# A change to a kernel

A Trainium2 kernel in raw Bass. Each change is traced through the code before it is run; then its result is given, and at the end why.

## The inputs

The reference program's inputs, by name, type and shape:

~~~text
x: float32 [32, 64, 256]
ctx_2048: float32 [32, 64, 256]
mask_BxS2_bf1: bool [32, 64]
L0_attn_wq: float32 [256, 256]
L0_attn_bq: float32 [256]
L0_attn_wk: float32 [256, 256]
L0_attn_bk: float32 [256]
L0_attn_wv: float32 [256, 256]
L0_attn_bv: float32 [256]
L0_attn_wo: float32 [256, 256]
L0_attn_bo: float32 [256]
L0_xattn_Wq: float32 [256, 256]
L0_xattn_Wk: float32 [256, 64]
L0_xattn_Wv: float32 [256, 64]
L0_xattn_Wo: float32 [256, 256]
L0_ffn_gate_w: float32 [8, 256]
L0_ffn_w_gate: float32 [8, 256, 176]
L0_ffn_w_up: float32 [8, 256, 176]
L0_ffn_w_down: float32 [8, 176, 256]
L0_ffn_shgate_w: float32 [256]
L0_ffn_shw_gate: float32 [256, 352]
L0_ffn_shw_up: float32 [256, 352]
L0_ffn_shw_down: float32 [352, 256]
~~~

## The kernel

This version passes the check below. Parts that the changes do not touch are left out, as marked.

~~~python
from contextlib import ExitStack
import numpy as np
import concourse.bass as bass
from concourse import mybir
F32 = mybir.dt.float32
U32 = mybir.dt.uint32
I32 = mybir.dt.int32
U8 = mybir.dt.uint8
BF16 = mybir.dt.bfloat16
F32R = mybir.dt.float32r
ALU = mybir.AluOpType
ACT = mybir.ActivationFunctionType
AX = mybir.AxisListType
P = 128
B, S, D = 32, 64, 256
TILES = B * S // P
KC = D // P
HEADS, DH = 16, 16
GROUPS = 4
SEQS = P // S
HALF = HEADS // 2
NE, H = 8, 176
HC = H // 2
HS = 352
HS_LAST = HS - 2 * P
ROUTE = NE + 1
SLOT_TILES = 2 * TILES + NE - 1
SPARE = SLOT_TILES * P + 2
REGION = B * S + P
ZERO_ROW = NE * REGION
ROW = D + 5
BATCHES = ((0, 12), (12, 4))
DRAIN_SHARED = 3
EARLY_SHARED = 10
PAIRS = TILES // 2
CHOICE_PARTS = {"nmx": 1, "prec": 1, "prob": NE, "is_top": NE, "top_e": 1, "sum": 1, "w_second": 1}
CHOICE_COLS = sum(CHOICE_PARTS.values())
W_GU = 0
W_DOWN = W_GU + NE * KC * 2 * H
W_SHGATE = W_DOWN + NE * 2 * D
W_SHUP = W_SHGATE + KC * HS
W_SHDOWN = W_SHUP + KC * HS
W_END = W_SHDOWN + 3 * D
FIRST_SPLIT = 1
W_PARTS = 14
WARM_UP = 7
W_PART = -(-W_END // (2 * W_PARTS)) * 2
W_ALL = W_PART * W_PARTS
STEADY = range(6, TILES - 2)
LN_EPS = 1e-5
DEN_EPS = 1e-8
BIG = float(np.finfo(np.float32).max)
def wait(eng, sem, count):
    if isinstance(count, int) and count <= 0:
        return
    eng.wait_ge(sem, count)
def has(t, ahead):
    return not isinstance(t, int) or 0 <= t + ahead < TILES
def splits(t):
    return not isinstance(t, int) or 0 <= t - FIRST_SPLIT < W_PARTS
def attention_iterations(eng, body, last, before_0, before_1):
    for t in range(-1, STEADY.start):
# ... lines 63 to 77 left out
def build(nc, a, out):
    with ExitStack() as ctx:
        def sb(name, shape, dt=F32):
            return ctx.enter_context(nc.sbuf_tensor(name, shape, dt))
        def sem(name):
            return ctx.enter_context(nc.semaphore(name))
# ... lines 84 to 137 left out
        with ExitStack() as projections:
            def sb_proj(name, shape, dt=F32):
                return projections.enter_context(nc.sbuf_tensor(name, shape, dt))
# ... lines 141 to 171 left out
        with ExitStack() as attention:
            def sb_attn(name, shape, dt=F32):
                return attention.enter_context(nc.sbuf_tensor(name, shape, dt))
# ... lines 175 to 221 left out
        xs_d = nc.dram_tensor("xs_rows", (ZERO_ROW + P, ROW), F32).ap()
        y_d = nc.dram_tensor("y_rows", (SPARE + 2 * B * S, D), F32).ap()
        ps = ctx.enter_context(nc.psum_tensor("ps", [P, 8, 512], F32))
        A0, A1, A2, A3, B0, B1, B2, B3 = range(8)
        TX, GT, UP, HT, DN, LG = 0, 1, 3, 5, 6, 7
        RANKS = (A0, LG)
        choice_of_batch = (ps[:, A2, :], choice1)
        EX, EG, EH, ED = 0, 2, 4, 6
        names = """x_first x_second x_rest w_kv b_kv w_q w_cross const_in ident_in heads_in mask_in ctx_in0 ctx_in1 w_out consts_v consts_p early_exp
            ln1_st ln1_mv ln1_ve ln1_rs ln1_done xn1T_mm xn1T_ready kv_mm q_mm k1_ready ke_ready kf_ready
            v_ready q1_ready qe_ready qf_ready kvs_mm kvs_ready numden_mm den_ready rden_ready o_ready oT_mm oT_ready
            attn_mm xbo_ready x1_ready
            ln2_st ln2_mv ln2_ve ln2_rs ln2_done xn2T_mm xn2T_ready ckv_mm q2_mm kbd_ready vbd_ready q2T_ready
            scores_mm bias_ready sc_ready smax_ready sub_ready exp_ready rsum_ready o2_ready o2T_mm
            prT_mm prT_ready pv_mm o2T_ready xo_mm x2_ready
# ... lines 237 to 246 left out
        sm = {n: sem(n) for n in names.split()}
# ... lines 248 to 252 left out
        W_OUT, W_CROSS, W_MASK, W_CONST = 2, 4, 3 + SEQS, 11
# ... lines 254 to 346 left out
        def _(pool):
            nc.gpsimd.memset(neg_half[:, :], -0.5).then_inc(sm["consts_p"], 1)
            nc.gpsimd.memset(eps[:, :], LN_EPS).then_inc(sm["consts_p"], 1)
            pool.wait_ge(sm["consts_p"], 2)
            def rstd(mv, ve, rs, mv_sem, ve_sem, rs_sem, n):
                pool.wait_ge(mv_sem, n)
                nc.gpsimd.tensor_tensor(ve, mv, eps[:, :], ALU.add).then_inc(ve_sem, 1)
                pool.wait_ge(ve_sem, n)
                nc.gpsimd.tensor_tensor(rs, ve, neg_half[:, :], ALU.pow).then_inc(rs_sem, 1)
            def rstd1(t):
                wait(pool, sm["ln1_done"], t)
                rstd(mv1[:, 1:2], st1[:, 0:1], rs1[:, :], sm["ln1_mv"], sm["ln1_ve"], sm["ln1_rs"], t + 1)
            def rstd2(t):
                wait(pool, sm["ln2_done"], t)
                rstd(mv2[:, 1:2], st2[:, 0:1], rs2[:, :], sm["ln2_mv"], sm["ln2_ve"], sm["ln2_rs"], t + 1)
            def rstd3(t):
                wait(pool, sm["ln3_rs"], t)
                rstd(mv3[:, 1:2], ve3[:, :], rs3[:, bass.ds(t, 1)], sm["ln3_mv"], sm["ln3_ve"], sm["ln3_rs"], t + 1)
                pool.wait_ge(sm["neg_mean_ready"], t + 1)
                pool.wait_ge(sm["ln3_rs"], t + 1)
                nc.gpsimd.tensor_tensor(nb3[:, bass.ds(t, 1)], neg_mean3[:, :], rs3[:, bass.ds(t, 1)], ALU.mult).then_inc(sm["ln3_nb"], 1)
            def add_bo(t):
                pool.wait_ge(sm["ln1_done"], t + 1)
                xt = x_all[:, bass.ds(t, 1), :].rearrange("p t d -> p (t d)")
                nc.gpsimd.tensor_tensor(xt, xt, bo[:, :], ALU.add).then_inc(sm["xbo_ready"], 1)
            def score_bias(t):
                wait(pool, sm["sc_ready"], t)
                ko = spread(key_off[:, bass.ds(t, 1), :], 1, HEADS)
                nc.gpsimd.tensor_tensor(bias_t[:, :].rearrange("p (h k) -> p h k", h=HEADS),
                                        alibi[:, :].rearrange("p (h k) -> p h k", h=HEADS), ko,
                                        ALU.add).then_inc(sm["bias_ready"], 1)
            def subtract_max(t):
                pool.wait_ge(sm["smax_ready"], t + 1)
                v = sc[:, :].rearrange("p (h k) -> p h k", h=HEADS)
                nc.gpsimd.tensor_tensor(v, v, spread(smax[:, :].rearrange("p (h o) -> p h o", o=1), 2, S),
                                        ALU.subtract).then_inc(sm["sub_ready"], 1)
            def split_low(c, half):
                pool.wait_ge(sm["w_hi_ready"], c + 1)
                cols = bass.ds(c * W_PART, W_PART)
                nc.gpsimd.tensor_tensor(w_lo[:, cols], w_stage[:, half, :], w_hi[:, cols].bitcast(F32),
                                        ALU.subtract).then_inc(sm["w_lo_ready"], 1)
            def row_ids():
                pool.wait_ge(sm["const_in"], 16 * W_CONST)
                nc.gpsimd.tensor_copy(x_send[:, :, D:D + 1].rearrange("p t o -> p (t o)"), out_rows[:, :]).then_inc(sm["ids_ready"], 1)
                nc.gpsimd.memset(x_send[:, :, D + 2:D + 3], 1.0).then_inc(sm["ids_ready"], 1)
            def send(t, b):
                pool.wait_ge(sm["pos_ready"], b + 1)
                pool.wait_ge(sm["fields_ready"], b + 1)
                pool.wait_ge(sm["ids_ready"], 2)
                pool.wait_ge(sm["row_ready"], t + 1)
                for r in range(2):
                    nc.gpsimd.indirect_dma_start(
                        out=xs_d[:, :], out_offset=bass.IndirectOffsetOnAxis(ap=pos[:, t, r:r + 1], axis=0),
                        in_=x_send[:, t, :], in_offset=None).then_inc(sm["sent"], 16)
            def body(t, q):
                if has(t, -2):
                    subtract_max(t - 2)
                if has(t, 0):
                    add_bo(t)
                if has(t, -1):
                    score_bias(t - 1)
                if has(t, -3):
                    rstd3(t - 3)
                if has(t, 0):
                    rstd2(t)
                if has(t, 2):
                    rstd1(t + 2)
                if splits(t):
                    split_low(t - FIRST_SPLIT, 1 - q)
            nc.gpsimd.memset(zeros[:, :], 0.0).then_inc(sm["zeros_ready"], 1)
            rstd1(0)
            def before_0():
                pool.wait_ge(sm["w_out"], 16 * W_OUT)
            def before_1():
                pool.wait_ge(sm["mask_in"], 16 * W_MASK)
                pool.wait_ge(sm["consts_v"], 11)
                row_ids()
            attention_iterations(pool, body, TILES, before_0, before_1)
            subtract_max(TILES - 2)
            score_bias(TILES - 1)
            rstd3(TILES - 3)
            send(0, 0)
            send(1, 0)
            subtract_max(TILES - 1)
            rstd3(TILES - 2)
            send(2, 0)
            send(3, 0)
            rstd3(TILES - 1)
            for b, (t0, n) in enumerate(BATCHES):
                for t in range(max(t0, 4), t0 + n):
                    send(t, b)
            def scatter_out(i, q):
                pool.wait_ge(sm["out_row_ready"], i + 1)
                pool.wait_ge(sm["e_y_ready"], i + 1)
                alone(pool, sm["pool_passed"])
                nc.gpsimd.indirect_dma_start(
                    out=y_d[:, :], out_offset=bass.IndirectOffsetOnAxis(ap=out_row[:, i:i + 1], axis=0),
                    in_=e_y[:, q, :], in_offset=None).then_inc(sm[f"ys_out{q}"], 16)
            for i in range(SLOT_TILES):
                scatter_out(i, i % 4)
            def sum_y(k):
                pool.wait_ge(sm[f"y_in{k}"], 16)
                nc.gpsimd.tensor_tensor(yg[:, k, :, 0, :], yg[:, k, :, 0, :], yg[:, k, :, 1, :], ALU.add).then_inc(sm["ysum_ready"], 1)
            for k in range(PAIRS):
                sum_y(k)
        @block.tensor
        def _(pe):
            T = nc.tensor
            def transpose_x(t):
                pe.wait_ge(sm["ln1_done"], t + 1)
                wait(pe, sm["xn2T_ready"], t - 1)
                for k in range(KC):
                    mm = T.transpose(ps[:, A0, k * P:(k + 1) * P], xn1[:, k * P:(k + 1) * P], ident[:, :])
                mm.then_inc(sm["xn1T_mm"], 1)
            def project_kv(t):
                pe.wait_ge(sm["xn1T_ready"], t + 1)
                if isinstance(t, int) and t == 0:
                    pe.wait_ge(sm["w_kv"], 16 * KC)
                for k in range(KC):
                    mm = T.matmul(ps[:, A2, :], xn1T[:, k, :], wkv[:, k, :], start=(k == 0), stop=(k == KC - 1))
                mm.then_inc(sm["kv_mm"], 1)
            def project_q(t):
                if isinstance(t, int) and t == 0:
                    pe.wait_ge(sm["w_q"], 16)
                for c in range(KC):
                    for k in range(KC):
                        mm = T.matmul(ps[:, A0, (KC + c) * P:(KC + c + 1) * P], wq[:, k, c * P:(c + 1) * P], xn1T[:, k, :],
                                      start=(k == 0), stop=(k == KC - 1))
                mm.then_inc(sm["q_mm"], 1)
            def key_value(t):
                pe.wait_ge(sm["kf_ready"], t + 1)
                pe.wait_ge(sm["v_ready"], t + 1)
                wait(pe, sm["x1_ready"], t)
                alone(pe, sm["pe_passed"])
                for s in range(SEQS):
                    rows = slice(s * S, (s + 1) * S)
                    for c in range(2):
                        for j in range(4):
                            g = c * 4 + j
                            mm = T.matmul(ps[32 * j:32 * j + 32, (A2, A1)[s], c * 33:c * 33 + 33],
                                          kf[rows, g * 32:g * 32 + 32], vo[rows, g, :], start=True, stop=True)
                mm.then_inc(sm["kvs_mm"], 1)
            def query_kv(t):
                pe.wait_ge(sm["kvs_ready"], t + 1)
                pe.wait_ge(sm["qf_ready"], t + 1)
                for c in range(2):
                    for s in range(SEQS):
                        mm = T.matmul(ps[s * S:(s + 1) * S, A1, c * (P + HALF):(c + 1) * (P + HALF)],
                                      qf[:, c, s * S:(s + 1) * S], kv_bd[:, s, c, :], start=True, stop=True)
                mm.then_inc(sm["numden_mm"], 1)
            def transpose_o(t):
                pe.wait_ge(sm["o_ready"], t + 1)
                for k in range(KC):
                    mm = T.transpose(ps[:, A1, k * P:(k + 1) * P], o[:, k * P:(k + 1) * P], ident[:, :])
                mm.then_inc(sm["oT_mm"], 1)
            def project_attn(t):
                pe.wait_ge(sm["oT_ready"], t + 1)
                for k in range(KC):
                    mm = T.matmul(ps[:, A1, 0:D], oT[:, k, :], wo[:, k, :], start=(k == 0), stop=(k == KC - 1))
                mm.then_inc(sm["attn_mm"], 1)
            def transpose_x2(t):
                pe.wait_ge(sm["q1_ready"], 2 * (t + 2 if has(t, 1) else t + 1))
                pe.wait_ge(sm["ln2_done"], t + 1)
                for k in range(KC):
                    mm = T.transpose(ps[:, A0, k * P:(k + 1) * P], xn2[:, k * P:(k + 1) * P], ident[:, :])
                mm.then_inc(sm["xn2T_mm"], 1)
            def project_ctx(t, q):
                pe.wait_ge(sm[f"ctx_in{q}"], 8 * (t - q) + 16)
                wait(pe, sm["sc_ready"], t)
                for k in range(KC):
                    T.matmul(ps[:, B2, 0:P], xwk[:, k, :], ctxT[:, q, k, :], start=(k == 0), stop=(k == KC - 1))
                for s in range(SEQS):
                    for r in range(2):
                        for k in range(KC):
                            mm = T.matmul(ps[r * S:(r + 1) * S, B2, 256 + s * S:256 + (s + 1) * S],
                                          ctxT[:, q, k, s * S:(s + 1) * S], xwv[:, k, :],
                                          start=(k == 0), stop=(k == KC - 1))
                mm.then_inc(sm["ckv_mm"], 1)
            def project_q2(t):
                pe.wait_ge(sm["xn2T_ready"], t + 1)
                wait(pe, sm["xn3T_ready"], t - 2)
                for c in range(KC):
                    for k in range(KC):
                        mm = T.matmul(ps[:, B3, c * P:(c + 1) * P], xwq[:, k, c * P:(c + 1) * P], xn2T[:, k, :],
                                      start=(k == 0), stop=(k == KC - 1))
                mm.then_inc(sm["q2_mm"], 1)
            def scores(t, c):
                if c == 0:
                    pe.wait_ge(sm["q2T_ready"], t + 1)
                    pe.wait_ge(sm["kbd_ready"], t + 1)
                    pe.wait_ge(sm["vbd_ready"], t + 1)
                    wait(pe, sm["prT_ready"], 2 * t)
                    wait(pe, sm["logits_ready"], t - 2)
                    alone(pe, sm["pe_passed"])
                for j in range(4):
                    q = slice(32 * j, 32 * j + 32)
                    for s in range(SEQS):
                        mm = T.matmul(ps[s * S:(s + 1) * S, B0 + j, c * P:(c + 1) * P],
                                      q2T[q, c, s * S:(s + 1) * S], k_bd[q, :, s * S:(s + 1) * S],
                                      start=True, stop=True)
                if c == 1:
                    mm.then_inc(sm["scores_mm"], 1)
            def transpose_probs(t):
                pe.wait_ge(sm["exp_ready"], t + 1)
                for b in range(8):
                    mm = T.transpose(ps[:, B0 + b // 4, (b % 4) * P:(b % 4 + 1) * P], sc[:, b * P:(b + 1) * P],
                                     ident[:, :])
                mm.then_inc(sm["prT_mm"], 1)
# ... lines 555 to 567 left out
            def transpose_o2(t):
                pe.wait_ge(sm["o2_ready"], t + 1)
                for k in range(KC):
                    mm = T.transpose(ps[:, A3, k * P:(k + 1) * P], o2[:, k * P:(k + 1) * P], ident[:, :])
                mm.then_inc(sm["o2T_mm"], 1)
# ... lines 573 to 577 left out
            def transpose_x3(t):
                pe.wait_ge(sm["ln3_done"], t + 1)
                pe.wait_ge(sm["sc_ready"], min(t + 3, TILES) if isinstance(t, int) else t + 3)
                for k in range(KC):
                    mm = T.transpose(ps[:, B3, k * P:(k + 1) * P], xn3[:, k * P:(k + 1) * P], ident[:, :])
                mm.then_inc(sm["xT_mm"], 1)
            def router(t):
                pe.wait_ge(sm["xn3T_ready"], t + 1)
                if isinstance(t, int):
                    wait(pe, sm["logits_ready"], t)
                pe.wait_ge(sm["vbd_ready"], min(t + 4, TILES) if isinstance(t, int) else t + 4)
                for k in range(KC):
                    mm = T.matmul(ps[:, B2, 0:ROUTE], xn3T[:, k, :], w_route[:, k, :], start=(k == 0), stop=(k == KC - 1))
                mm.then_inc(sm["route_mm"], 1)
            def ranks(b):
                t0, n = BATCHES[b]
                bank = RANKS[b]
                hots = slice(t0 * NE, (t0 + n) * NE)
                pe.wait_ge(sm["hotb_ready"], b + 1)
                for r in range(2):
                    T.matmul(ps[:, bank, 0:n * NE], before_b[:, :], hot_b[:, r, hots], start=(r == 0), stop=(r == 1))
                for r in range(2):
                    mm = T.matmul(ps[:, bank, n * NE:2 * n * NE], ones_b[:, :], hot_b[:, r, hots], start=(r == 0), stop=(r == 1))
                mm.then_inc(sm["rank_mm"], 1)
            def keep_warm(bank, n):
                for _ in range(n):
                    T.matmul(ps[:, bank, 0:D], zeros[:, 0:P], zeros[:, 0:D], start=True, stop=True)
            def fill_warm(t, n):
                if isinstance(t, int) and t < 2:
                    keep_warm(A3, n)
            def body(t, q):
                if has(t, -4):
                    transpose_x3(t - 4)
                if has(t, -1):
                    fill_warm(t, 2)
                if has(t, -1):
                    project_ctx(t - 1, 1 - q)
                if has(t, 0):
                    query_kv(t)
                if has(t, 1):
                    transpose_x(t + 1)
                if has(t, -1):
                    project_q2(t - 1)
                if has(t, 0):
                    fill_warm(t, 1)
                    transpose_o(t)
                if has(t, 1):
                    project_kv(t + 1)
                if has(t, -4):
                    router(t - 4)
                if has(t, -2):
                    transpose_probs(t - 2)
                if has(t, 0):
                    project_attn(t)
                if has(t, 1):
                    project_q(t + 1)
                if has(t, -2):
                    probs_values(t - 2, q)
                if has(t, -1):
                    scores(t - 1, 0)
                if has(t, -2):
                    transpose_o2(t - 2)
                if has(t, -1):
                    scores(t - 1, 1)
                if has(t, 1):
                    key_value(t + 1)
                fill_warm(t, 2)
                if has(t, 1) and not has(t, 0):
                    fill_warm(t, 4)
                if has(t, 0):
                    transpose_x2(t)
                if has(t, -2):
                    project_cross(t - 2)
            def before_0():
                pe.wait_ge(sm["w_out"], 16 * W_OUT)
            def before_1():
                pe.wait_ge(sm["w_cross"], 16 * W_CROSS)
                pe.wait_ge(sm["const_in"], 16 * W_CONST)
                pe.wait_ge(sm["consts_v"], 11)
            pe.wait_ge(sm["zeros_ready"], 1)
            keep_warm(B3, WARM_UP)
            pe.wait_ge(sm["ident_in"], 16)
            attention_iterations(pe, body, TILES, before_0, before_1)
            def product(out_ap, hi, lo, rows, cols, first, last):
                for lhs, rhs, st, en in ((hi, w_hi, first, False), (hi, w_lo, False, False), (lo, w_hi, False, last)):
                    mm = T.matmul(out_ap, lhs, rhs[rows, cols], start=st, stop=en)
                return mm
            def transpose_sx(t):
                pe.wait_ge(sm["row_ready"], t + 1)
                wait(pe, sm["s_xl_ready"], t)
                wait(pe, sm["s_hl_ready"], min(t, DRAIN_SHARED))
                for k in range(KC):
# ... lines 670 to 716 left out
            probs_values(14, 0)
            scores(15, 0)
            scores(15, 1)
            pe.wait_ge(sm["pos_ready"], 1)
            transpose_sh(0, 0, A0)
# ... lines 722 to 811 left out
                    pe.wait_ge(sm["pos_ready"], 2)
                if 1 <= i <= SLOT_TILES:
                    transpose_h(i - 1, 1 - p)
                if i + 2 < SLOT_TILES:
                    transpose_slots(i + 2, (i + 2) % 4)
                if i >= SLOT_TILES - 1:
                    pe.wait_ge(sm["e_xl_ready"], SLOT_TILES)
                    transpose_sx(late + 1)
                if i > SLOT_TILES:
                    transpose_sh(late - 1, (late - 1) % 2)
                if 2 <= i <= SLOT_TILES:
                    expert_down(i - 2, p, expert[i - 2])
            pe.wait_ge(sm["e_y_ready"], SLOT_TILES)
            for t in range(EARLY_SHARED + 2, TILES + 2):
                if t < TILES:
                    shared_gate_up(t, t % 2)
                if t + 1 < TILES:
                    transpose_sx(t + 1)
                if t - 1 < TILES:
                    transpose_sh(t - 1, (t - 1) % 2)
                shared_down(t - 2, t % 2)
        @block.scalar
        def _(act):
            A = nc.scalar
            def k_exp(t):
                act.wait_ge(sm["k1_ready"], t + 1)
                wait(act, sm["kf_ready"], t)
                A.activation(ke[:, :], k1[:, :], ACT.Exp, bias=minus_one[:, :]).then_inc(sm["ke_ready"], 1)
            def q_exp(t):
                act.wait_ge(sm["q_mm"], t + 1)
                if isinstance(t, int) and t == 0:
                    act.wait_ge(sm["consts_v"], 4)
                wait(act, sm["qf_ready"], t)
                for c in range(KC):
                    A.activation(q1[:, c, :], ps[:, A0, (KC + c) * P:(KC + c + 1) * P], ACT.Identity,
                                 bias=bq1[:, c:c + 1]).then_inc(sm["q1_ready"], 1)
                act.wait_ge(sm["q1_ready"], 2 * (t + 1))
                A.activation(qe[:, :, :], q1[:, :, :], ACT.Exp, bias=minus_one[:, :]).then_inc(sm["qe_ready"], 1)
            def copy_xn2T(t):
                act.wait_ge(sm["xn2T_mm"], t + 1)
                wait(act, sm["q2_mm"], t)
                A.activation(xn2T[:, :, :].rearrange("p c t -> p (c t)"), ps[:, A0, 0:D], ACT.Copy).then_inc(sm["xn2T_ready"], 1)
            def copy_prT(t):
                act.wait_ge(sm["prT_mm"], t + 1)
                wait(act, sm["pv_mm"], t)
                for b in range(2):
                    A.activation(prT[:, 4 * b:4 * b + 4, :].rearrange("p c t -> p (c t)"), ps[:, B0 + b, :],
                                 ACT.Copy).then_inc(sm["prT_ready"], 1)
            def scale_q2(t):
                act.wait_ge(sm["q2_mm"], t + 1)
                wait(act, sm["scores_mm"], t)
                A.activation(q2T[:, :, :].rearrange("p c t -> p (c t)"), ps[:, B3, 0:D], ACT.Copy,
                             scale=DH ** -0.5).then_inc(sm["q2T_ready"], 1)
            def copy_oT(t):
                act.wait_ge(sm["oT_mm"], t + 1)
                wait(act, sm["attn_mm"], t)
                A.activation(oT[:, :, :].rearrange("p c t -> p (c t)"), ps[:, A1, 0:D], ACT.Copy).then_inc(sm["oT_ready"], 1)
            def copy_o2T(t):
                act.wait_ge(sm["o2T_mm"], t + 1)
                wait(act, sm["xo_mm"], t)
                A.activation(o2T[:, :, :].rearrange("p c t -> p (c t)"), ps[:, A3, 0:D], ACT.Copy).then_inc(sm["o2T_ready"], 1)
            def copy_xn1T(t):
                act.wait_ge(sm["xn1T_mm"], t + 1)
                wait(act, sm["q_mm"], t)
                A.activation(xn1T[:, :, :].rearrange("p c t -> p (c t)"), ps[:, A0, 0:D], ACT.Copy).then_inc(sm["xn1T_ready"], 1)
            def score_exp(t):
                act.wait_ge(sm["sub_ready"], t + 1)
                A.activation(sc[:, :], sc[:, :], ACT.Exp).then_inc(sm["exp_ready"], 1)
            def split_high(c, half):
                act.wait_ge(sm[f"w_part{half}"], 8 * (c - half) + 16)
                A.activation(w_hi[:, bass.ds(c * W_PART, W_PART)], w_stage[:, half, :], ACT.Copy).then_inc(sm["w_hi_ready"], 1)
# ... lines 883 to 885 left out
            def copy_xn3T(t):
                act.wait_ge(sm["xT_mm"], t + 1)
                wait(act, sm["route_mm"], t)
                A.activation(xn3T[:, :, :].rearrange("p c t -> p (c t)"), ps[:, B3, 0:D], ACT.Copy).then_inc(sm["xn3T_ready"], 1)
            def ln3_norm(t):
                act.wait_ge(sm["ln3_nb"], t + 1)
                wait(act, sm["xT_mm"], t)
                normalise3(t, xn3[:, :]).then_inc(sm["ln3_done"], 1)
                normalise3(t, x_send[:, bass.ds(t, 1), 0:D].rearrange("p t d -> p (t d)")).then_inc(sm["row_ready"], 1)
            def route_exp(b):
                t0, n = BATCHES[b]
                act.wait_ge(sm["lgs_ready"], b + 1)
                A.activation(pe8[:, t0:t0 + n, :], lgs[:, t0:t0 + n, :], ACT.Exp).then_inc(sm["pe8_ready"], 1)
            def shared_gates(b):
                t0, n = BATCHES[b]
                T = slice(t0, t0 + n)
                act.wait_ge(sm["logits_ready"], T.stop)
                A.activation(sgt[:, T], lg[:, T, NE:NE + 1].rearrange("p t o -> p (t o)"), ACT.Tanh, scale=0.5).then_inc(sm["sgt_ready"], 1)
                act.wait_ge(sm["sgt_ready"], b + 1)
                A.activation(sg4[:, T], sgt[:, T], ACT.Identity, bias=quarter[:, :], scale=0.25).then_inc(sm["sg4_ready"], 1)
            def k_block(t):
                act.wait_ge(sm["ckv_mm"], t + 1)
                wait(act, sm["scores_mm"], t)
                for h in range(2):
                    last = A.activation(k_bd[:, h, :], ps[:, B2, 0:P], ACT.Copy,
                                        scale=row_head[:, h:h + 1])
                last.then_inc(sm["kbd_ready"], 1)
            def v_block(t, q):
                wait(act, sm["pv_mm"], t - 1)
                vv = ps[:, B2, 256:384].rearrange("p (g h e) -> p g h e", h=2, e=DH)
                for h in range(2):
                    last = A.activation(v_bd[:, q, :, h, 0:DH], vv[:, :, h, :], ACT.Copy, scale=row_half[:, h:h + 1])
                last.then_inc(sm["vbd_ready"], 1)
            def body(t, q):
                if has(t, -4):
                    copy_xn3T(t - 4)
                if has(t, 1):
                    copy_xn1T(t + 1)
                if has(t, -1):
                    k_block(t - 1)
                    v_block(t - 1, 1 - q)
                if has(t, -2):
                    score_exp(t - 2)
                if has(t, -1):
                    scale_q2(t - 1)
                if has(t, 0):
                    copy_oT(t)
                if splits(t):
                    split_high(t - FIRST_SPLIT, 1 - q)
                if has(t, 1):
                    k_exp(t + 1)
                if isinstance(t, int) and t == TILES - 1:
                    route_exp(0)
                if has(t, -2):
                    copy_prT(t - 2)
                if has(t, 1):
                    q_exp(t + 1)
                if has(t, -3):
                    ln3_norm(t - 3)
                if has(t, -2):
                    copy_o2T(t - 2)
                if has(t, 0):
                    copy_xn2T(t)
            act.dma_start(wkv[:, 0, :], a["wkv"][:, 0, :]).then_inc(sm["w_kv"], 16)
            act.dma_start(ident[:, :], a["ident"]).then_inc(sm["ident_in"], 16)
            act.dma_start(bkv[:, :], bcast(a["bkv"], 2 * D)).then_inc(sm["b_kv"], 16)
            act.dma_start(bq1[:, :], a["bq"]).then_inc(sm["b_kv"], 16)
            act.wait_ge(sm["consts_v"], 2)
            A.activation(early[:, :], minus_one[:, :], ACT.Exp).then_inc(sm["early_exp"], 1)
            def before_0():
                pass
            def before_1():
                act.wait_ge(sm["mask_in"], 16 * W_MASK)
                act.wait_ge(sm["consts_v"], 11)
            attention_iterations(act, body, TILES, before_0, before_1)
            def shared_x_high(t, p):
                act.wait_ge(sm["s_xT_mm"], t + 1)
                wait(act, sm["s_up_mm"], t - 1)
                A.activation(s_xh[:, p, :, :].rearrange("p c t -> p (c t)"), ps[:, TX, 0:D], ACT.Copy).then_inc(sm["s_xh_ready"], 1)
            def shared_tanh(t, bank):
                act.wait_ge(sm["s_gate_mm"], t + 1)
                wait(act, sm["s_gg_ready"], t)
                A.activation(s_th[:, :], ps[:, bank, 0:HS], ACT.Tanh, scale=0.5).then_inc(sm["s_th_ready"], 1)
            def sh_high(t, p, bank=HT):
                act.wait_ge(sm["hT_mm"], t + 1)
                wait(act, sm["s_down_mm"], t - 1)
                A.activation(s_hh[:, p, 0:2, :].rearrange("p c t -> p (c t)"), ps[:, bank, 0:2 * P], ACT.Copy)
                A.activation(s_hh[0:HS_LAST, p, 2, :], ps[0:HS_LAST, bank, 2 * P:3 * P], ACT.Copy).then_inc(sm["s_hh_ready"], 1)
# ... lines 974 to 985 left out
            shared_x_high(0, 0)
            k_block(15)
            v_block(15, 1)
            scale_q2(15)
            score_exp(14)
            shared_gates(0)
# ... lines 992 to 1070 left out
        def _(v):
            V = nc.vector
# ... lines 1073 to 1075 left out
            V.memset(vo[:, :, 32:33], 1.0).then_inc(sm["consts_v"], 1)
            def ln1_stats(t):
                wait(v, sm["ln1_rs"], t)
                wait(v, sm["ln1_done"], t)
                alone(v, sm["dve_passed"])
                V.bn_stats(st1[:, :], xt(t)).then_inc(sm["ln1_st"], 1)
                v.wait_ge(sm["ln1_st"], t + 1)
                alone(v, sm["dve_passed"])
                V.bn_aggr(mv1[:, :], st1[:, :]).then_inc(sm["ln1_mv"], 1)
            def ln1_norm(t):
                v.wait_ge(sm["ln1_rs"], t + 1)
                wait(v, sm["xn1T_mm"], t)
                V.tensor_scalar(xn1[:, :], xt(t), mv1[:, 0:1], rs1[:, :], ALU.subtract, ALU.mult).then_inc(sm["ln1_done"], 1)
            def k_v_bias(t):
                v.wait_ge(sm["kv_mm"], t + 1)
                wait(v, sm["kf_ready"], t)
                V.tensor_tensor(k1[:, :], ps[:, A2, 0:D], bkv[:, 0:D], ALU.add).then_inc(sm["k1_ready"], 1)
                wait(v, sm["kvs_mm"], t)
                V.tensor_tensor(vo[:, :, 0:32], ps[:, A2, D:2 * D].rearrange("p (g e) -> p g e", e=32),
                                bkv[:, D:2 * D].rearrange("p (g e) -> p g e", e=32), ALU.add).then_inc(sm["v_ready"], 1)
            def k_feature(t):
                v.wait_ge(sm["ke_ready"], t + 1)
                V.scalar_tensor_tensor(out=kf[:, :], in0=k1[:, :], scalar=1.0, in1=ke[:, :], op0=ALU.max,
                                       op1=ALU.min).then_inc(sm["kf_ready"], 1)
            def q_feature(t):
                v.wait_ge(sm["qe_ready"], t + 1)
                wait(v, sm["numden_mm"], t)
                V.scalar_tensor_tensor(out=qf[:, :, :].rearrange("p c t -> p (c t)"),
                                       in0=q1[:, :, :].rearrange("p c t -> p (c t)"), scalar=1.0,
                                       in1=qe[:, :, :].rearrange("p c t -> p (c t)"), op0=ALU.max,
                                       op1=ALU.min).then_inc(sm["qf_ready"], 1)
            def block_diagonal(t):
                v.wait_ge(sm["kvs_mm"], t + 1)
                wait(v, sm["numden_mm"], t)
                for s in range(SEQS):
                    g = ps[:, (A2, A1)[s], 0:66].rearrange("p (c o e) -> p c o e", o=1, e=33)
                    bm = spread(block_mask[:, :].rearrange("p (o j e) -> p o j e", o=1, e=32), 1, 2)
                    oh = spread(own_head[:, :].rearrange("p (o j) -> p o j", o=1), 1, 2)
                    V.tensor_tensor(kv_bd[:, s, :, 0:P].rearrange("p c (j e) -> p c j e", e=32),
                                    spread(g[:, :, :, 0:32], 2, 4), bm, ALU.mult)
                    last = V.tensor_tensor(kv_bd[:, s, :, P:P + HALF],
                                           spread(g[:, :, :, 32:33].rearrange("p c o e -> p c (o e)"), 2, HALF), oh, ALU.mult)
                last.then_inc(sm["kvs_ready"], 1)
            def divide(t):
                nd = ps[:, A1, 0:2 * (P + HALF)].rearrange("p (c n) -> p c n", c=2)
                v.wait_ge(sm["numden_mm"], t + 1)
                V.tensor_scalar(den[:, :, :], nd[:, :, P:P + HALF], DEN_EPS, None, ALU.add).then_inc(sm["den_ready"], 1)
                v.wait_ge(sm["den_ready"], t + 1)
                V.reciprocal(rden[:, :, :], den[:, :, :]).then_inc(sm["rden_ready"], 1)
                v.wait_ge(sm["rden_ready"], t + 1)
                wait(v, sm["oT_mm"], t)
                V.tensor_tensor(o[:, :].rearrange("p (c h e) -> p c h e", c=2, e=DH),
                                nd[:, :, 0:P].rearrange("p c (h e) -> p c h e", e=DH),
                                spread(rden[:, :, :].rearrange("p c (h o) -> p c h o", o=1), 3, DH),
                                ALU.mult).then_inc(sm["o_ready"], 1)
            def residual1(t):
                v.wait_ge(sm["attn_mm"], t + 1)
                v.wait_ge(sm["xbo_ready"], t + 1)
                V.tensor_tensor(xt(t), ps[:, A1, 0:D], xt(t), ALU.add).then_inc(sm["x1_ready"], 1)
            def ln2_stats(t):
                v.wait_ge(sm["x1_ready"], t + 1)
                wait(v, sm["ln2_rs"], t)
                wait(v, sm["ln2_done"], t)
                alone(v, sm["dve_passed"])
                V.bn_stats(st2[:, :], xt(t)).then_inc(sm["ln2_st"], 1)
                v.wait_ge(sm["ln2_st"], t + 1)
                alone(v, sm["dve_passed"])
                V.bn_aggr(mv2[:, :], st2[:, :]).then_inc(sm["ln2_mv"], 1)
            def ln2_norm(t):
                v.wait_ge(sm["ln2_rs"], t + 1)
                wait(v, sm["xn2T_mm"], t)
                V.tensor_scalar(xn2[:, :], xt(t), mv2[:, 0:1], rs2[:, :], ALU.subtract, ALU.mult).then_inc(sm["ln2_done"], 1)
            def score_add(t):
                v.wait_ge(sm["scores_mm"], t + 1)
                v.wait_ge(sm["bias_ready"], t + 1)
                wait(v, sm["prT_mm"], t)
                V.tensor_tensor(sc[:, :].rearrange("p (j c) -> p j c", j=4), ps[:, B0:B3 + 1, 0:256],
                                bias_t[:, :].rearrange("p (j c) -> p j c", j=4), ALU.add).then_inc(sm["sc_ready"], 1)
            def score_max(t):
                v.wait_ge(sm["sc_ready"], t + 1)
                wait(v, sm["sub_ready"], t)
                V.tensor_reduce(smax[:, :], sc[:, :].rearrange("p (h k) -> p h k", h=HEADS), AX.X,
                                ALU.max).then_inc(sm["smax_ready"], 1)
            def scale_values(t):
                nd = ps[:, A3, 0:HEADS * (DH + 1)].rearrange("p (h e) -> p h e", e=DH + 1)
                v.wait_ge(sm["pv_mm"], t + 1)
                V.reciprocal(rsum[:, :], nd[:, :, DH:DH + 1].rearrange("p h o -> p (h o)")).then_inc(sm["rsum_ready"], 1)
                v.wait_ge(sm["rsum_ready"], t + 1)
                wait(v, sm["o2T_mm"], t)
                V.tensor_tensor(o2[:, :].rearrange("p (h e) -> p h e", e=DH), nd[:, :, 0:DH],
                                spread(rsum[:, :].rearrange("p (h o) -> p h o", o=1), 2, DH), ALU.mult).then_inc(sm["o2_ready"], 1)
            def residual2(t):
                v.wait_ge(sm["xo_mm"], t + 1)
                V.tensor_tensor(xt(t), ps[:, A3, 0:D], xt(t), ALU.add).then_inc(sm["x2_ready"], 1)
            def ln3_stats(t):
                v.wait_ge(sm["x2_ready"], t + 1)
                alone(v, sm["dve_passed"])
                V.bn_stats(st3[:, :], xt(t)).then_inc(sm["ln3_st"], 1)
                v.wait_ge(sm["ln3_st"], t + 1)
                wait(v, sm["ln3_ve"], t)
                wait(v, sm["neg_mean_ready"], t)
                alone(v, sm["dve_passed"])
                V.bn_aggr(mv3[:, :], st3[:, :]).then_inc(sm["ln3_mv"], 1)
            def negate_mean3(t):
                v.wait_ge(sm["ln3_mv"], t + 1)
                wait(v, sm["ln3_nb"], t)
                V.tensor_scalar(neg_mean3[:, :], mv3[:, 0:1], -1.0, None, ALU.mult).then_inc(sm["neg_mean_ready"], 1)
            def keep_logits(t):
                v.wait_ge(sm["route_mm"], t + 1)
                V.tensor_copy(lg[:, bass.ds(t, 1), :].rearrange("p t e -> p (t e)"), ps[:, B2, 0:ROUTE]
                              ).then_inc(sm["logits_ready"], 1)
# ... lines 1187 to 1206 left out
            def route_scores(b):
                T, n = tiles_of(b)
                v.wait_ge(sm["logits_ready"], T.stop)
                chained(V.tensor_reduce(choice(b, "nmx"), lg[:, T, 0:NE], AX.X, ALU.max))
                V.tensor_tensor(lgs[:, T, :], lg[:, T, 0:NE], by_expert(choice(b, "nmx")), ALU.subtract).then_inc(sm["lgs_ready"], 1)
            def route_softmax(b):
                T, n = tiles_of(b)
                v.wait_ge(sm["pe8_ready"], b + 1)
                chained(V.tensor_reduce(psum8[:, T], pe8[:, T, :], AX.X, ALU.add))
                chained(V.reciprocal(choice(b, "prec"), psum8[:, T]))
                chained(V.tensor_tensor(choices(b, "prob"), pe8[:, T, :], by_expert(choice(b, "prec")), ALU.mult))
            def route_choose(b, r):
                T, n = tiles_of(b)
                prob, is_top, top, top_e = choices(b, "prob"), choices(b, "is_top"), tops[:, r, T], choice(b, "top_e")
                chained(V.tensor_reduce(top, prob, AX.X, ALU.max))
                chained(V.tensor_tensor(is_top, prob, by_expert(top), ALU.is_equal))
                chained(V.tensor_tensor(is_top, is_top, by_tile(rev8[:, :], n), ALU.mult))
                chained(V.tensor_reduce(top_e, is_top, AX.X, ALU.max))
                chained(V.tensor_tensor(hot[:, r, T, :], by_expert(top_e), by_tile(rev8[:, :], n), ALU.is_equal))
                if r == 0:
                    chained(V.tensor_copy(x_send[:, T, D + 4:D + 5].rearrange("p t o -> p (t o)"), top_e))
                    chained(V.scalar_tensor_tensor(out=prob, in0=hot[:, 0, T, :], scalar=-2.0, in1=prob, op0=ALU.mult, op1=ALU.add))
# ... lines 1229 to 1272 left out
                chained(V.scalar_tensor_tensor(out=jump[:, :], in0=til[:, :], scalar=float(-P), in1=region_row[:, :],
                                               op0=ALU.mult, op1=ALU.add))
            def slot_table():
                slots_x = spread(iota_slot[:, :].rearrange("p (i o) -> p i o", o=1), 2, NE)
                chained(V.tensor_tensor(ge[:, :, :], slots_x, by_tile(cum[:, :], SLOT_TILES), ALU.is_ge))
                chained(V.tensor_reduce(slot_e[:, :], ge[:, :, :], AX.X, ALU.add))
                V.tensor_scalar(slot_ei[:, :], slot_e[0:1, :], float(NE - 1), None, ALU.min).then_inc(sm["slots_ready"], 1)
                chained(V.tensor_scalar(slot_rev[:, :], slot_e[:, :], -1.0, float(NE), ALU.mult, ALU.add))
                chained(V.tensor_tensor(ge[:, :, :], ge[:, :, :], by_tile(jump[:, :], SLOT_TILES), ALU.mult))
                chained(V.tensor_reduce(row_jump[:, :], ge[:, :, :], AX.X, ALU.add))
                chained(V.scalar_tensor_tensor(out=row0[:, :], in0=iota_slot[:, :], scalar=float(P), in1=row_jump[:, :],
                                               op0=ALU.mult, op1=ALU.add))
                V.tensor_scalar(row0_i[:, :], row0[0:1, :], float(ZERO_ROW), None, ALU.min).then_inc(sm["starts_ready"], 1)
            def cross_constants():
                v.wait_ge(sm["w_cross"], 16 * W_CROSS)
                v.wait_ge(sm["mask_in"], 16 * W_MASK)
                for h in range(2):
                    V.tensor_copy(v_bd[:, :, :, h, DH:DH + 1].rearrange("p q g o -> p (q g) o"),
                                  spread(row_half[:, h:h + 1].rearrange("p (g o) -> p g o", o=1), 1, SEQS * GROUPS)
                                  ).then_inc(sm["consts_v"], 1)
                V.tensor_scalar(key_off[:, :, :], mask_u8[:, :, :], -1.0, BIG, ALU.add, ALU.mult).then_inc(sm["consts_v"], 1)
                v.wait_ge(sm["const_in"], 16 * W_CONST)
                V.tensor_copy(before_b[:, :], before[:, :]).then_inc(sm["consts_v"], 1)
                V.memset(ones_b[:, :], 1.0).then_inc(sm["consts_v"], 1)
                V.memset(ones8[:, :], 1.0).then_inc(sm["consts_v"], 1)
                V.memset(quarter[:, :], 0.25).then_inc(sm["consts_v"], 1)
                v.wait_ge(sm["consts_v"], 11)
            def body(t, q):
                if has(t, 0):
                    divide(t)
                if has(t, -3):
                    residual2(t - 3)
                    ln3_stats(t - 3)
                if has(t, 1):
                    k_v_bias(t + 1)
                    k_feature(t + 1)
                if has(t, -3):
                    negate_mean3(t - 3)
                if has(t, -4):
                    keep_logits(t - 4)
                routed = isinstance(t, int) and t == TILES - 1
                if routed:
                    route_scores(0)
                if has(t, 0):
                    residual1(t)
                    ln2_stats(t)
                if has(t, -2):
                    scale_values(t - 2)
                if routed:
                    route_softmax(0)
                if has(t, 0):
                    ln2_norm(t)
                if routed:
                    route_choose(0, 0)
                if has(t, 1):
                    q_feature(t + 1)
                if has(t, 2):
                    ln1_stats(t + 2)
                if has(t, -1):
                    score_add(t - 1)
                if has(t, 1):
                    block_diagonal(t + 1)
                if has(t, -1):
                    score_max(t - 1)
                if has(t, 2):
                    ln1_norm(t + 2)
                if isinstance(t, int) and t == 0:
                    cross_constants()
            v.wait_ge(sm["x_first"], 16)
            ln1_stats(0)
            ln1_norm(0)
            v.wait_ge(sm["b_kv"], 32)
            V.tensor_scalar(bkv[:, 0:D], bkv[:, 0:D], 1.0, None, ALU.add).then_inc(sm["consts_v"], 1)
            V.tensor_scalar(bq1[:, :], bq1[:, :], 1.0, None, ALU.add).then_inc(sm["consts_v"], 1)
            v.wait_ge(sm["heads_in"], 32)
            v.wait_ge(sm["consts_v"], 4)
            v.wait_ge(sm["x_second"], 16)
            def before_0():
                pass
            def before_1():
                v.wait_ge(sm["x_rest"], 16)
            attention_iterations(v, body, TILES, before_0, before_1)
            def shared_x_low(t, p):
                v.wait_ge(sm["s_xh_ready"], t + 1)
                V.tensor_tensor(s_xl[:, p, :, :].rearrange("p c t -> p (c t)"), ps[:, TX, 0:D],
                                s_xh[:, p, :, :].rearrange("p c t -> p (c t)").bitcast(F32), ALU.subtract).then_inc(sm["s_xl_ready"], 1)
            def shared_h(t, p, gate, up):
                v.wait_ge(sm["s_th_ready"], t + 1)
                V.scalar_tensor_tensor(out=s_gg[:, :], in0=s_th[:, :], scalar=1.0, in1=ps[:, gate, 0:HS],
                                       op0=ALU.add, op1=ALU.mult).then_inc(sm["s_gg_ready"], 1)
                v.wait_ge(sm["s_gg_ready"], t + 1)
                v.wait_ge(sm["s_up_mm"], t + 1)
                wait(v, sm["hT_mm"], t - 1)
                V.scalar_tensor_tensor(out=s_h[:, p, :], in0=s_gg[:, :], scalar=sg4[:, bass.ds(t, 1)], in1=ps[:, up, 0:HS],
# ... lines 1367 to 1390 left out
            route_weights(0)
            negate_mean3(13)
            keep_logits(12)
            route_rows(0)
            scale_values(14)
            v.wait_ge(sm["sg4_ready"], 1)
            shared_h(0, 0, A1, A2)
            score_add(15)
            score_max(15)
            sh_low(0, 0, A0)
            residual2(14)
            ln3_stats(14)
            residual3(0, A1)
            shared_x_low(1, 1)
            negate_mean3(14)
            keep_logits(13)
            shared_h(1, 1, A1, A2)
# ... lines 1408 to 1411 left out
            ln3_stats(15)
            negate_mean3(15)
            residual3(1, A1)
            shared_x_low(2, 0)
# ... lines 1416 to 1421 left out
            shared(3)
            route_softmax(1)
            route_choose(1, 0)
            shared(4)
# ... lines 1426 to 1517 left out
def kernel(**inputs):
# ... lines 1519 to 1522 left out
    def chunks(w, c=KC):
        return np.ascontiguousarray(w.reshape(c, w.shape[0] // c, w.shape[1]).transpose(1, 0, 2))
# ... lines 1525 to 1541 left out
    arrays = {
# ... lines 1543 to 1552 left out
        "rev8": np.tile(NE - np.arange(NE, dtype=np.float32), (P, 1)),
        **{f"not_first{b}": np.tile((np.arange(NE * (n + 1)) % (n + 1) > 0).astype(np.float32), (P, 1))
           for b, (_, n) in enumerate(BATCHES)},
        "base": np.tile(np.arange(NE, dtype=np.float32) * REGION, (P, 1)),
        "base_tile": np.tile(np.arange(NE, dtype=np.float32) * (REGION // P), (P, 1)),
        "region_row": np.tile(np.array([REGION] * (NE - 1) + [ZERO_ROW], np.float32), (P, 1)),
        "iota_slot": np.tile(np.arange(SLOT_TILES, dtype=np.float32), (P, 1)),
# ... lines 1560 to 1571 left out
    for name, arr in arrays.items():
        feeds[f"in_{name}_dram"] = arr
        args[name] = nc.dram_tensor(f"in_{name}_dram", arr.shape, _mybir.dt.from_np(arr.dtype), kind="ExternalInput").ap()
    out = nc.dram_tensor("out_0_dram", (B, S, D), F32, kind="ExternalOutput").ap()
# ... lines 1576 to 1579 left out
~~~

## The check

Each version is built for the chip and then run in the instruction-level simulator with its race detector on. The run must end, and the outputs must be finite and agree with the reference within bounds. A version can fail by a data race, a semaphore race, a deadlock, NaN or inf, wrong values, a read of memory that it has not written, or a refusal by the build. The simulator fills memory that was never written with NaN and refuses most reads of bytes that still belong to an earlier tile.

## Change 1, to the kernel above

~~~diff
--- before.py
+++ after.py
@@ -403,15 +403,16 @@
                     subtract_max(t - 2)
                 if has(t, 0):
                     add_bo(t)
+                if has(t, 2):
+                    rstd1(t + 2)
                 if has(t, -1):
                     score_bias(t - 1)
                 if has(t, -3):
                     rstd3(t - 3)
                 if has(t, 0):
                     rstd2(t)
-                if has(t, 2):
-                    rstd1(t + 2)
                 if splits(t):
+                    pool.wait_ge(sm["ln2_done"], t + 1)
                     split_low(t - FIRST_SPLIT, 1 - q)
             nc.gpsimd.memset(zeros[:, :], 0.0).then_inc(sm["zeros_ready"], 1)
             rstd1(0)
@@ -610,35 +611,33 @@
                     transpose_x3(t - 4)
                 if has(t, -1):
                     fill_warm(t, 2)
-                if has(t, -1):
                     project_ctx(t - 1, 1 - q)
-                if has(t, 0):
-                    query_kv(t)
                 if has(t, 1):
                     transpose_x(t + 1)
                 if has(t, -1):
                     project_q2(t - 1)
                 if has(t, 0):
+                    query_kv(t)
+                if has(t, 1):
+                    project_kv(t + 1)
+                if has(t, 0):
                     fill_warm(t, 1)
                     transpose_o(t)
                 if has(t, 1):
-                    project_kv(t + 1)
+                    project_q(t + 1)
+                if has(t, -2):
+                    transpose_probs(t - 2)
                 if has(t, -4):
                     router(t - 4)
-                if has(t, -2):
-                    transpose_probs(t - 2)
                 if has(t, 0):
                     project_attn(t)
-                if has(t, 1):
-                    project_q(t + 1)
                 if has(t, -2):
                     probs_values(t - 2, q)
                 if has(t, -1):
                     scores(t - 1, 0)
+                    scores(t - 1, 1)
                 if has(t, -2):
                     transpose_o2(t - 2)
-                if has(t, -1):
-                    scores(t - 1, 1)
                 if has(t, 1):
                     key_value(t + 1)
                 fill_warm(t, 2)
@@ -837,7 +836,7 @@
                 act.wait_ge(sm["k1_ready"], t + 1)
                 wait(act, sm["kf_ready"], t)
                 A.activation(ke[:, :], k1[:, :], ACT.Exp, bias=minus_one[:, :]).then_inc(sm["ke_ready"], 1)
-            def q_exp(t):
+            def q_bias(t):
                 act.wait_ge(sm["q_mm"], t + 1)
                 if isinstance(t, int) and t == 0:
                     act.wait_ge(sm["consts_v"], 4)
@@ -845,6 +844,7 @@
                 for c in range(KC):
                     A.activation(q1[:, c, :], ps[:, A0, (KC + c) * P:(KC + c + 1) * P], ACT.Identity,
                                  bias=bq1[:, c:c + 1]).then_inc(sm["q1_ready"], 1)
+            def q_exp(t):
                 act.wait_ge(sm["q1_ready"], 2 * (t + 1))
                 A.activation(qe[:, :, :], q1[:, :, :], ACT.Exp, bias=minus_one[:, :]).then_inc(sm["qe_ready"], 1)
             def copy_xn2T(t):
@@ -919,21 +919,20 @@
             def body(t, q):
                 if has(t, -4):
                     copy_xn3T(t - 4)
+                if has(t, -1):
+                    k_block(t - 1)
                 if has(t, 1):
                     copy_xn1T(t + 1)
                 if has(t, -1):
-                    k_block(t - 1)
                     v_block(t - 1, 1 - q)
+                    scale_q2(t - 1)
                 if has(t, -2):
                     score_exp(t - 2)
-                if has(t, -1):
-                    scale_q2(t - 1)
                 if has(t, 0):
                     copy_oT(t)
-                if splits(t):
-                    split_high(t - FIRST_SPLIT, 1 - q)
                 if has(t, 1):
                     k_exp(t + 1)
+                    q_bias(t + 1)
                 if isinstance(t, int) and t == TILES - 1:
                     route_exp(0)
                 if has(t, -2):
@@ -942,6 +941,8 @@
                     q_exp(t + 1)
                 if has(t, -3):
                     ln3_norm(t - 3)
+                if splits(t):
+                    split_high(t - FIRST_SPLIT, 1 - q)
                 if has(t, -2):
                     copy_o2T(t - 2)
                 if has(t, 0):
@@ -1298,44 +1299,41 @@
                 V.memset(quarter[:, :], 0.25).then_inc(sm["consts_v"], 1)
                 v.wait_ge(sm["consts_v"], 11)
             def body(t, q):
+                if has(t, 2):
+                    ln1_stats(t + 2)
                 if has(t, 0):
                     divide(t)
                 if has(t, -3):
                     residual2(t - 3)
                     ln3_stats(t - 3)
+                    negate_mean3(t - 3)
                 if has(t, 1):
                     k_v_bias(t + 1)
                     k_feature(t + 1)
-                if has(t, -3):
-                    negate_mean3(t - 3)
+                if has(t, 2):
+                    ln1_norm(t + 2)
                 if has(t, -4):
                     keep_logits(t - 4)
                 routed = isinstance(t, int) and t == TILES - 1
                 if routed:
                     route_scores(0)
+                    route_softmax(0)
                 if has(t, 0):
                     residual1(t)
                     ln2_stats(t)
+                if has(t, 1):
+                    q_feature(t + 1)
                 if has(t, -2):
                     scale_values(t - 2)
-                if routed:
-                    route_softmax(0)
                 if has(t, 0):
                     ln2_norm(t)
+                if has(t, -1):
+                    score_add(t - 1)
+                    score_max(t - 1)
+                if has(t, 1):
+                    block_diagonal(t + 1)
                 if routed:
                     route_choose(0, 0)
-                if has(t, 1):
-                    q_feature(t + 1)
-                if has(t, 2):
-                    ln1_stats(t + 2)
-                if has(t, -1):
-                    score_add(t - 1)
-                if has(t, 1):
-                    block_diagonal(t + 1)
-                if has(t, -1):
-                    score_max(t - 1)
-                if has(t, 2):
-                    ln1_norm(t + 2)
                 if isinstance(t, int) and t == 0:
                     cross_constants()
             v.wait_ge(sm["x_first"], 16)
~~~

### Trace

1. Hunks in order.
 - Pool body: `rstd1(t + 2)` moves up behind `add_bo`; `split_low` gains a wait on `ln2_done`.
 - PE body: `transpose_x`, `project_q2` (A0, B3) precede `query_kv` (A1); `project_kv` (A2) and `project_q` (A0) precede `transpose_probs`, now ahead of `router`; `scores(...,1)` precedes `transpose_o2`.
 - ACT: `q_exp` is split into `q_bias` (A0 to `q1`) and `q_exp`; `k_block`, `scale_q2`, `split_high` move.
 - DVE body: `ln1_stats` goes first, `ln1_norm` follows `k_feature`; `negate_mean3`, `q_feature`, `route_softmax`, `score_max`, `route_choose` move.

2. Can Pool stall? `rstd1(t+2)` needs `ln1_mv` t+3, produced by the first DVE call of body t, which, besides its own `ln1_st`, waits only on earlier `ln1_rs` and `ln1_done`. The new wait needs `ln2_done` t+1; `splits` gives t=1..14, so values 2..15. `rstd2(t)` precedes it on Pool, so `ln2_norm(t)` can finish. `split_high` waits on `ln3_nb` through `ln3_norm(t-3)`, and `rstd3(t-3)` is earlier on Pool. No cycle there.

3. DVE and PE at t=8: `ln1_norm(10)` waits `xn1T_mm` 10, from `transpose_x(9)`, which waits `ln1_done` 10 and `xn2T_ready` 8, all from body 7. `k_v_bias(9)` needs `project_kv(9)`, behind `query_kv(8)`, whose `kvs_ready` 9 and `qf_ready` 9 come from DVE body 7. `k_feature(9)` needs `k_exp(9)`, behind `copy_oT(8)`, fed by `divide(8)`, earlier on DVE. `keep_logits(4)` needs `router(4)`, behind `transpose_probs(6)`, whose `exp_ready` 7 comes from `score_exp(6)` after Pool's `subtract_max(6)`. It progresses.

4. At t=15, does `route_softmax(0)` block? `route_scores(0)` has raised `lgs_ready` after `keep_logits(11)`; ACT reaches `route_exp(0)` after `copy_oT(15)`, fed by `divide(15)`. The use of `chained` is left out, but the printed wait on `pe8_ready` is satisfiable.

5. Are `q1`, `qe` safe after the split? `q_bias` keeps `wait(act, sm["qf_ready"], t)`, and `q_exp` follows it on ACT with its `q1_ready` wait. Both old readers have finished by then.

6. Banks A1, A2: `project_kv(t+1)` still follows `query_kv(t)`'s `kvs_ready` wait, so `block_diagonal(t)` has left A2. `key_value(t+1)` waits `x1_ready` t+1, so `residual1(t)` has left A1. For B0-B3, `scores(t-1,0)` waits on `q2T_ready`, `kbd_ready`, `vbd_ready`, `prT_ready` 2(t-1), `logits_ready` t-3; the second half needs nothing from `transpose_o2`, which writes A3.

7. Bank A0: what separates `transpose_x(t+1)` from ACT's `q_bias(t)`, which reads `ps[:, A0, (KC + c) * P:...]`? The columns differ (0:256 against 256:512) but the bank is one, all 128 partitions. The Trainium skill's PSUM page says a TensorE write and a ScalarE read of one bank and quadrant collide even at disjoint columns. Formerly `query_kv(t)` came first with `qf_ready` t+1, implying `q1` was read out. Now for t>=1, `transpose_x2(t-1)` in the preceding body waits `q1_ready` 2(t+1), which still covers it.

8. First trips by hand. PE body -1: `transpose_x(0)`, `project_kv(0)`, `project_q(0)` raising `q_mm` to 1, `key_value(0)`, warm-ups in A3; `transpose_x2` is skipped since `has(-1, 0)` is false. PE body 0: `transpose_x(1)` waits `ln1_done` 2, while `wait(pe, sm["xn2T_ready"], 0)` returns at once.

9. Does `ln1_done` 2 imply `q_bias(0)`? DVE body -1 formerly ran `q_feature(0)` before `ln1_norm(1)`; now it is `k_v_bias(0)`, `k_feature(0)`, `ln1_norm(1)`, then `q_feature(0)`. `ln1_norm(1)` waits `ln1_rs` 2 and `xn1T_mm` 1 only. `key_value(0)` waits `kf_ready` 1 and `v_ready` 1; `kf_ready` reaches ACT's `k_exp(0)`, which precedes `q_bias(0)`. `before_0` waits on `w_out`, a weight load. The body of `attention_iterations` is left out; no printed wait on PE carries `q1_ready` 2. The A0 transpose and ACT's A0 read are therefore unordered, with only elapsed time separating them.

10. Weighing: no deadlock found and values are otherwise preserved. The one fault is the t=0 A0 bank conflict, opened by moving both `query_kv` and `ln1_norm`. It is possible by schedule, yet unordered for a race detector. Forecast: a data race on PSUM bank A0 between `transpose_x(1)` and `q_bias(0)`.

Verdict before the run: it fails with a data race (chance of passing: 24 in 100).

### Result

The version failed with a data race.

~~~text
PsumBankConflict: PSUM bank conflict (core 0): PE WRITE(ps) and the earlier Activation READ(ps) both use PSUM bank 0, partitions 0-31, and nothing orders them: the earlier instruction is Activation instruction #9 and engine PE is only synchronized with Activation instructions through #7.
Prior Instruction I-6227 : ACT Activation out=[dt.float32@q1_set+128:[[256, 128], [1, 128]]] in=[dt.float32@ps_set+384:[[4096, 128], [1, 128]], dt.float32@bq1_set+1:[[2, 128], [1, 1]], 1, 0] func=ActivationFunctionType.Identity  update:S[q1_ready]++1
Current Instruction I-1714 :  PE Matmult wait:S[ln1_done]>=2 out=[dt.float32@ps_set:[[4096, 128], [1, 128]]] in=[dt.float32@ident_set:[[128, 128], [1, 128]], dt.float32@xn1_set:[[256, 128], [1, 128]]] start_tensor_calc=True stop_tensor_calc=True is_transpose=True tile_size=(128, 128) tile_position=(0, 0) 
~~~

## Trying a fix

Step 9 found this. I-1714 is `transpose_x(1)` waiting for `ln1_done` 2; I-6227 is `q_bias(0)`'s second read, raising `q1_ready` to 2. PE is synchronized only through Activation #7, short of #9. The moved `query_kv` no longer protects this call, so `transpose_x(t)` must require `q1_ready` 2t.

~~~diff
--- before.py
+++ after.py
@@ -455,4 +455,5 @@
             T = nc.tensor
             def transpose_x(t):
+                wait(pe, sm["q1_ready"], 2 * t)
                 pe.wait_ge(sm["ln1_done"], t + 1)
                 wait(pe, sm["xn2T_ready"], t - 1)
~~~

For tile 1 the wait covers both reads of `q_bias(0)`; for tile 0 `wait` skips it. Later tiles repeat the count already required by `transpose_x2`. `q_bias(t)` needs `project_q(t)`, issued one body earlier, so no cycle appears. Banks A1 to B3 keep their printed waits. The remaining risk is a hidden conflict in the left-out tail, where `route_choose(0, 0)` now follows `score_max(14)`. A pass is likelier. Chance of passing: 80 in 100.

The patched version passed the check.

The run confirms that this order was the one missing for the check; the patched version was not run on a chip. The patch cures the fault: `transpose_x(1)` now waits for both reads of `q_bias(0)`. It adds no further order on later tiles and keeps every move of change 1, giving up only the overlap of those reads with `transpose_x(1)`. The feared conflict in the left-out tail did not appear. The pair that the try places there, `score_max(14)` and then `route_choose(0, 0)`, stands in the printed vector body at t=15, not in the tail.

## Why change 1 failed

The Trainium skill's PSUM page gives the rule that the message applies: a TensorE write and a ScalarE read of one bank and quadrant collide at disjoint columns too.

Before the change these lines had two protections: `query_kv(0)` and its `qf_ready` wait came first on PE, and `q_feature(0)` came before `ln1_norm(1)` on the vector queue. A chip would show the fault only where the accesses overlap in time.

The trace in hindsight. The forecast was right, and by the real cause. Step 9 decided it, and step 7 supplied the bank rule and limited the gap to t=0. One remark in step 4 is wrong, that the use of `chained` is left out: its calls in `route_scores` and `route_softmax` are printed, and its definition is not. Step 9 could not see whether the left-out part of `attention_iterations` adds a wait between bodies -1 and 0; the message settles that doubt. The try's cause names only the moved `query_kv`; the moved `ln1_norm`, which step 10 names too, was needed to open the gap. No second fault was named, and the patched version shows none to the check.

To carry over. When a block is moved ahead of another on one engine's queue, list every wait the overtaken block performed, and every producer order behind the moved block's own waits, then check the first trip separately for PSUM accesses in the same bank.
